# A change to a kernel

A Trainium2 kernel in raw Bass. Each change is traced through the code before it is run; then its result is given, and at the end why.

## The inputs

From the reference program:

~~~python
kernel_name = 'mk_flamingo_gated_d1_seqx_r4_c58f4e'
~~~

The reference program's inputs, by name, type and shape:

~~~text
x: float32 [4, 1024, 256]
ctx_1024: float32 [4, 77, 256]
mask_BxS2_ff1: float32 [4, 77]
g_xattn: float32 [1]
g_ffn: float32 [1]
L0_xattn_wq: float32 [256, 256]
L0_xattn_wk: float32 [256, 256]
L0_xattn_wv: float32 [256, 256]
L0_xattn_ln_gamma: float32 [256]
L0_xattn_ln_beta: float32 [256]
L0_xattn_dense_w: float32 [256, 256]
L0_xattn_dense_b: float32 [256]
L0_ffn_wqkv: float32 [2, 256, 1536]
L0_ffn_q_scale: float32 [2, 64]
L0_ffn_k_scale: float32 [2, 64]
L0_ffn_wo: float32 [2, 512, 256]
L0_ffn_ln_g: float32 [2, 256]
L0_ffn_ln_b: float32 [2, 256]
L0_ffn_w1: float32 [2, 256, 1364]
L0_ffn_b1: float32 [2, 1364]
L0_ffn_w2: float32 [2, 682, 256]
L0_ffn_b2: float32 [2, 256]
~~~

## The kernel

This version passes the check below. Parts that the changes do not touch are left out, as marked.

~~~python
from contextlib import ExitStack
import numpy as np
import concourse.bass as bass
from concourse import mybir
from concourse.alu_op_type import AluOpType as ALU
ACT = mybir.ActivationFunctionType
AX = mybir.AxisListType
F32 = mybir.dt.float32
BF16 = mybir.dt.bfloat16
F32R = mybir.dt.float32r
P = 128
D = 256
DC = D // P
NB, S = 4, 1024
WPB = S // P
NT = NB * WPB
G = 4
NG = NT // G
SLOTS = WPB + 1
CTX = 77
XH, XD = 16, 16
XHC = P // XD
KVC = P + XHC
# ... lines 24 to 35 left out
EPS5, EPS6 = 1e-5, 1e-6
def position_tables():
# ... lines 38 to 50 left out
    return np.ascontiguousarray(t4.reshape(WPB, P, 2, 2, HD).transpose(1, 0, 2, 3, 4))
# ... lines 52 to 66 left out
def program(nc, x, ctx_in, mask_in, g_xattn, g_ffn, wq, wk, wv, xg, xb, dw, db,
# ... lines 68 to 70 left out
    with ctx:
# ... lines 72 to 79 left out
        def sem(name):
            return ctx.enter_context(nc.semaphore(name))
        state = sb("state", [P, NB * SLOTS, D])
# ... lines 83 to 105 left out
        tab = sb("tab", [P, WPB, 2, 2, HD])
# ... lines 107 to 147 left out
        ps = [ctx.enter_context(nc.psum_tensor(f"ps{i}", [P, 512], F32)) for i in range(8)]
        xw = sb("xw", [P, DC, 3 * D], over="w1_hi")
        dw_sb = sb("dw_sb", [P, DC, D], over="w1_hi", skip=DC * 3 * D)
        gam_r = sb("gam_r", [P, D])
        bet_r = sb("bet_r", [P, D])
# ... lines 153 to 156 left out
        em = sb("em", [CTX, NB])
        blocks = sb("blocks", [P, DC, KVC])
        kvs = sb("kvs", [P, NB, DC, KVC], over="kH")
        cst = sb("cst", [P, 2 * G, 6])
        cmv = sb("cmv", [P, 2 * G, 2])
        cve = sb("cve", [P, 2 * G])
        crs = sb("crs", [P, 2 * G])
        eps_row = sb("eps_row", [P, D])
        mh8 = sb("mh8", [P, 2 * G])
        norms = ("lnx", "lnq", "lno0", "lno1", "lnf0", "lnf1")
# ... lines 167 to 170 left out
        kvh = sb("kvh", [CTX, NB, 2, D], over="vring")
        kp = sb("kp", [CTX, NB, D], over="sq")
        vp = sb("vp", [CTX, NB, DC, KVC], over="pT")
        zinv = sb("zinv", [P, G, XH])
        ctx_sb = sb("ctx_sb", [CTX, NB, D], over="hf")
        ctxT = sb("ctxT", [P, DC, NB, P], over="kL")
        xn = sb("xn", [P, G, D], over="probs")
        xnT = sb("xnT", [P, 2, DC, 2 * P], over="probs", skip=G * D)
        qn = sb("qn", [P, G, D], over="hf")
        reluT = sb("reluT", [P, DC, WPB, 2, S // 16], over="rot")
        qTs = sb("qTs", [P, DC, WPB, P], over="vring")
# ... lines 182 to 188 stand in the diff
        zeroed = sem("zeroed"); consts_set = sem("consts_set"); tanh_done = sem("tanh_done")
        folded = sem("folded")
        c_T = sem("c_T"); c_Tc = sem("c_Tc"); c_kv = sem("c_kv"); c_st = sem("c_st"); c_ag = sem("c_ag")
        c_ve = sem("c_ve"); c_rs = sem("c_rs"); c_norm = sem("c_norm"); c_aff = sem("c_aff")
        c_kvs = sem("c_kvs"); c_done = sem("c_done"); c_ones = sem("c_ones")
        L = {t: [sem(f"{t}_{w}") for w in ("stats", "moments", "var", "rstd", "normed")]
             for t in norms}
        x_ready = sem("x_ready")
        L["lnf0"][4] = L["lnf1"][4] = x_ready
        L["lno0"][4] = L["lno1"][4] = sem("lno_scaled")
        n_neg = {t: sem(f"{t}_neg") for t in ("lnx", "lnq")}; n_rs = {t: sem(f"{t}_inverse") for t in ("lnx", "lnq")}
        a_xb = sem("a_xb")
        a_xT = sem("a_xT"); a_xTc = sem("a_xTc"); a_q = sem("a_q"); a_qT = sem("a_qT")
        a_relu = sem("a_relu"); a_qp = sem("a_qp"); a_att = sem("a_att"); a_zd = sem("a_zd"); a_z = sem("a_z")
        a_an = sem("a_an"); a_aT = sem("a_aT"); a_aTc = sem("a_aTc"); a_y = sem("a_y"); a_yb = sem("a_yb")
        a_g = sem("a_g"); a_b = sem("a_b"); a_x1 = sem("a_x1")
        tab_sin = sem("tab_sin"); tab_ready = sem("tab_ready")
        hT_ps = sem("hT_ps"); hT_ready = sem("hT_ready"); proj_done = sem("proj_done"); v_ready = sem("v_ready")
        squared = sem("squared"); summed = sem("summed"); clipped = sem("clipped"); logged = sem("logged")
        guessed = sem("guessed"); newton = sem("newton"); rn_ready = sem("rn_ready"); q_prod = sem("q_prod")
        khat_ready = sem("khat_ready"); k_prod = sem("k_prod"); qkT_ps = sem("qkT_ps"); q_hi = sem("q_hi"); q_lo = sem("q_lo"); k_hi = sem("k_hi"); k_lo = sem("k_lo")
        scored = sem("scored"); maxed = sem("maxed"); bias_ready = sem("bias_ready"); exped = sem("exped")
        pT_ps = sem("pT_ps"); pT0_ready = sem("pT0_ready"); pT1_ready = sem("pT1_ready"); pTB_ready = sem("pTB_ready"); pv_done = sem("pv_done")
        linv_ready = sem("linv_ready"); on_ready = sem("on_ready"); oT_ps = sem("oT_ps"); oT_ready = sem("oT_ready")
        wo_done = sem("wo_done"); x_attn = sem("x_attn")
        f_st = sem("f_st"); f_mv = sem("f_mv"); f_ve = sem("f_ve"); f_rs = sem("f_rs"); f_hn = sem("f_hn")
        f_hT = sem("f_hT"); f_hTc = sem("f_hTc"); f_w1 = sem("f_w1"); f_gel = sem("f_gel"); f_hid = sem("f_hid")
        f_w2 = sem("f_w2"); f_x = sem("f_x")
        summed_out = sem("summed_out")
        attn_hi = sem("attn_hi"); attn_lo = sem("attn_lo")
        w1_rounded = sem("w1_rounded"); w1_split = sem("w1_split"); w2_rounded = sem("w2_rounded"); w2_split = sem("w2_split"); d_x1 = [sem("d_x1_0"), sem("d_x1_1")]; d_x1_back = sem("d_x1_back")
        hTlo_ready = sem("hTlo_ready"); oTlo_ready = sem("oTlo_ready")
        f_hnhi = sem("f_hnhi"); f_hnlo = sem("f_hnlo"); f_hidhi = sem("f_hidhi"); f_hidlo = sem("f_hidlo")
        block = ctx.enter_context(nc.Block())
        N_CONST = 15
        HALF_SPLIT = ((0, 0), (0, 1), (1, 0))
        def f32(ap):
            return ap.bitcast(F32)
        def slot(k, u):
            v = G * k + (k >> 1) + u + 1
            return v if isinstance(v, int) else v.with_bounds(min_val=1, max_val=NB * SLOTS - G + u)
        def attn_parts():
            return [tuple(w[:, :, i * INNER:(i + 1) * INNER] for w in (wqkv_in, *wqkv_s)) for i in range(3)]\
                + [(wo_in, *wo_s)]
        x_view = x.rearrange("b (w p) d -> p (b w) d", p=P)
# ... lines 234 to 243 stand in the diff
                sp.dma_start(r[:, :], v.partition_broadcast(P)).then_inc(d_const, 16)
            sp.dma_start(tanh_g[:, 0:1], g_xattn.partition_broadcast(P)).then_inc(d_const, 16)
            sp.dma_start(tanh_g[:, 1:2], g_ffn.partition_broadcast(P)).then_inc(d_const, 16)
            with nc.allow_non_contiguous_dma(reason="columns of small vectors"):
# ... lines 248 to 255 stand in the diff
                sp.dma_start(tab[:, :, :, :, :], tables_in).then_inc(d_attn_w, 16)
                sp.dma_start(qks[:, 0, :], q_scale[l].partition_broadcast(P)).then_inc(d_attn_w, 16)
                sp.dma_start(qks[:, 1, :], k_scale[l].partition_broadcast(P)).then_inc(d_attn_w, 16)
            def load_ffn_weights(l):
                sp.dma_start(w1_in, w1[l].rearrange("(c p) n -> p c n", p=P)).then_inc(d_ffn_w, 16)
                sp.dma_start(w2_in[0:MC, 0:NM - 1, :], w2[l][0:MC * (NM - 1), :].rearrange("(m p) n -> p m n", p=MC))\
                  .then_inc(d_ffn_w, 16)
                sp.dma_start(w2_in[0:MW[-1], NM - 1, :], w2[l][MC * (NM - 1):HID, :]).then_inc(d_ffn_w, 16)
                sp.dma_start(b2r[:, :], b2[l].partition_broadcast(P)).then_inc(d_ffn_w, 16)
                with nc.allow_non_contiguous_dma(reason="columns of small vectors"):
                    sp.dma_start(lnc[:, 0, :], ln_g[l].rearrange("(c p) -> p c", p=P)).then_inc(d_ffn_w, 16)
# ... lines 267 to 273 left out
            def load_shifted(dst, s, s_before, n, done):
                half = slice(P, D)
                sp.dma_start(dst[:, :, 0:P], state[:, bass.ds(s, n), 0:P]).then_inc(done, 16)
                sp.dma_start(dst[1:P - 1, :, half], state[0:P - 2, bass.ds(s, n), half]).then_inc(done, 16)
                sp.dma_start(dst[P - 1:P, :, half], state[P - 2:P - 1, bass.ds(s, n), half]).then_inc(done, 16)
                sp.dma_start(dst[0:1, :, half], state[P - 1:P, bass.ds(s_before, n), half]).then_inc(done, 16)
# ... lines 280 to 285 left out
            for l in range(LAYERS):
                with sp.Fori(l * NT, (l + 1) * NT, 2) as tile:
                    first = sp.snap((tile + (tile >> 3) + 1 - l * NB * SLOTS).with_bounds(min_val=1, max_val=NB * SLOTS - 2))
# ... lines 289 to 299 left out
                with sp.Fori(l * NT, (l + 1) * NT, G) as tile:
                    first = sp.snap((tile + (tile >> 3) + 1 - l * NB * SLOTS).with_bounds(min_val=1, max_val=NB * SLOTS - G))
# ... lines 302 to 314 left out
        def _(pool):
            pool.dma_start(mask_sb[:, :, :, :, :], masks_in).then_inc(d_small, 16)
            pool.dma_start(identb[:, :], ident_in).then_inc(d_small, 16)
# ... lines 318 to 320 left out
            pool.memset(eps_row[:, :], EPS6)
            pool.memset(mh8[:, :], -0.5).then_inc(consts_set, 1)
            pool.memset(state[:, :, :].rearrange("p (b s) d -> p b s d", b=NB)[:, :, 0, :], 0.0).then_inc(zeroed, 1)
            pool.wait_ge(consts_set, 1)
            pool.wait_ge(c_ve, 1)
            pool.tensor_tensor(crs[0:CTX, :], cve[0:CTX, :], mh8[0:CTX, :], ALU.pow).then_inc(c_rs, 1)
            def rstd(t, k):
                pool.wait_ge(L[t][2], k + 1)
                pool.tensor_tensor(crs_of[t][:, :], cve_of[t][:, :], mh8[:, 0:G], ALU.pow).then_inc(L[t][3], 1)
            def rstd_and_shift(t, k):
                pool.wait_ge(L[t][2], k + 1)
                pool.wait_ge(L[t][4], G * k)
                pool.tensor_tensor(crs_of[t][:, :], cve_of[t][:, :], mh8[:, 0:G], ALU.pow).then_inc(n_rs[t], 1)
                pool.tensor_tensor(cnm_of[t][:, :], cmv_of[t][:, :, 0], minus_one[:, :], ALU.mult).then_inc(n_neg[t], 1)
                pool.wait_ge(n_rs[t], k + 1)
                pool.wait_ge(n_neg[t], k + 1)
                pool.tensor_tensor(cnm_of[t][:, :], cnm_of[t][:, :], crs_of[t][:, :], ALU.mult).then_inc(L[t][3], 1)
            def add_beta(k):
                pool.wait_ge(folded, 1)
                for j in range(G):
# ... lines 341 to 357 stand in the diff
                    rstd_and_shift("lnx", k)
                    rstd_and_shift("lnq", k)
# ... lines 360 to 371 stand in the diff
            with pool.Fori(0, NB - 1) as b:
                sequence(b, True)
            sequence(NB - 1, False)
            for s in range(2):
                pool.wait_ge(d_x1[s], 16 * NB)
            with pool.Fori(0, LAYERS) as l:
                pool.wait_ge(x_ready, (l + 1) * NT)
                pool.tensor_tensor(fence[:, :], one[:, :], one[:, :], ALU.mult)
                for i in range(2):
                    pool.memset(f32(kH[:, i, :, G - 1, :]), 0.0).then_inc(rings_zeroed, 1)
                pool.memset(f32(kL[:, :, G - 1, :]), 0.0).then_inc(rings_zeroed, 1)
                pool.memset(vring[:, G - 1, :], 0.0).then_inc(rings_zeroed, 1)
                def rotate_keys(t, w):
# ... lines 385 to 387 left out
                    pool.tensor_tensor(rot[:, 1, 0, :].rearrange("p (h d) -> p h d", h=H), src,
                                       tab[:, bass.ds(w, 1), 1, 0, :].to_broadcast((P, H, HD)), ALU.mult)
                    dst = rot[:, 1, 1, :].rearrange("p (h a e) -> p h a e", h=H, a=2)
                    src = khat[:, :].rearrange("p (h a e) -> p h a e", h=H, a=2)
                    for a in range(2):
                        ins = pool.tensor_tensor(
                            dst[:, :, 1 - a, :], src[:, :, a, :],
                            tab[:, bass.ds(w, 1), 1, 1, a * 32:a * 32 + 32].to_broadcast((P, H, 32)), ALU.mult)
                    ins.then_inc(k_prod, 1)
                def split_w1(k):
# ... lines 398 to 400 left out
                    pool.tensor_tensor(w1_hi[:, piece], w1_flat[:, piece], one[:, 0:1].to_broadcast((P, width)), ALU.mult)\
                        .then_inc(w1_rounded, 1)
                    pool.wait_ge(w1_rounded, l * PIECES + k + 1)
                    pool.tensor_tensor(fence[:, :], one[:, :], one[:, :], ALU.mult)
                    pool.tensor_tensor(w1_lo[:, piece], w1_flat[:, piece], f32(w1_hi[:, piece]), ALU.subtract)\
                        .then_inc(w1_split, 1)
                def split_w2():
                    parts = ((slice(0, MC), slice(0, NM - 1)), (slice(0, MW[-1]), slice(NM - 1, NM)))
                    for rows, m in parts:
                        width = (m.stop - m.start) * D
                        pool.tensor_tensor(w2_s[0][rows, m, :].rearrange("p m n -> p (m n)"),
                                           w2_in[rows, m, :].rearrange("p m n -> p (m n)"),
                                           one[rows, 0:1].to_broadcast((rows.stop, width)), ALU.mult).then_inc(w2_rounded, 1)
                    for i, (rows, m) in enumerate(parts):
                        pool.wait_ge(w2_rounded, 2 * l + i + 1)
                        pool.tensor_tensor(w2_s[1][rows, m, :], w2_in[rows, m, :], f32(w2_s[0][rows, m, :]),
                                           ALU.subtract).then_inc(w2_split, 1)
                pool.wait_ge(tab_ready, l + 1)
                rotate_keys(l * NT, 0)
                with pool.Fori(0, NG - 1) as k:
                    for u in range(G):
                        rotate_keys(l * NT + G * k + u + 1, (G * k + u + 1) & (WPB - 1))
# ... lines 423 to 426 left out
                for u in range(G - 1):
                    rotate_keys(l * NT + G * (NG - 1) + u + 1, (G * (NG - 1) + u + 1) % WPB)
# ... lines 429 to 431 left out
                def add_b2(g):
                    for j in range(G):
                        pool.wait_ge(f_x, l * NT + G * g + j + 1)
                        tile = state[:, bass.ds(slot(g, j), 1), :].rearrange("p a d -> p (a d)")
                        pool.tensor_tensor(tile, tile, b2r[:, :], ALU.add).then_inc(x_ready, 1)
                def split_hnT(g):
                    for c in range(DC):
                        pool.wait_ge(f_hnhi, (l * NG + g) * DC + c + 1)
                        pool.tensor_tensor(hnTl[:, c, :], hnT[:, c, :], f32(hnTh[:, c, :]), ALU.subtract)\
                            .then_inc(f_hnlo, 1)
                def split_hid(g, nxt):
                    for m in range(NM):
                        pool.wait_ge(f_hidhi, (l * NG + g) * NM + m + 1)
                        pool.tensor_tensor(hidl[0:MW[m], m, :], hid[0:MW[m], m, :], f32(hidh[0:MW[m], m, :]),
                                           ALU.subtract).then_inc(f_hidlo, 1)
# ... lines 447 to 457 left out
        def _(act):
            act.wait_ge(d_const, 16 * N_CONST)
            act.activation(tanh_g[:, :], tanh_g[:, :], ACT.Tanh).then_inc(tanh_done, 1)
            for b in range(NB):
                act.wait_ge(c_T, b + 1)
                act.activation(ctxT[:, :, b, 0:CTX], ps[b][:, 0:D].rearrange("p (c t) -> p c t", c=DC)[:, :, 0:CTX],
                               ACT.Copy).then_inc(c_Tc, 1)
# ... lines 465 to 469 left out
            def x_in(k):
                normalise("lnx", k, lambda j: state[:, bass.ds(slot(k, j), 1), :].rearrange("p a d -> p (a d)"), xn)
# ... lines 472 to 475 left out
            def q_in(k):
                normalise("lnq", k, lambda j: ps[2 + j // 2][:, (j % 2) * D:(j % 2 + 1) * D], qn)
            def q_out(k, s):
                for i in range(2):
                    act.wait_ge(a_qT, 2 * k + i + 1)
                    a0 = (2 * s + i) * 2 * P // 16
                    for c in range(DC):
                        act.activation(reluT[:, c, :, :, a0:a0 + 2 * P // 16],
                                       ps[i][:, c * D:(c + 1) * D].rearrange("p (a i m) -> p m i a", i=2, m=WPB),
                                       ACT.Relu, bias=xgc[:, 1, c:c + 1], scale=xgc[:, 0, c:c + 1]).then_inc(a_relu, 1)
            for k in range(2):
                x_in(k)
                q_in(k)
                q_out(k, k)
            def sequence(b, nxt):
# ... lines 491 to 503 stand in the diff
                    q_out(k + 1, 1)
            with act.Fori(0, NB - 1) as b:
                sequence(b, True)
            sequence(NB - 1, False)
            with act.Fori(0, LAYERS) as l:
                act.preload_act_table_set("natural_log_exp_and_others")
                act.wait_ge(d_attn_w, (l + 1) * 16 * 5)
                for loaded, hi, _ in attn_parts():
                    act.activation(hi, loaded, ACT.Copy).then_inc(attn_hi, 1)
                def copy_hT(t):
# ... lines 514 to 617 left out
                gelus(NG - 1)
        @block.tensor
        def _(pe):
            pe.wait_ge(d_const, 16 * N_CONST)
            for b in range(NB):
                for c in range(DC):
                    mm = pe.transpose(ps[b][:, c * P:c * P + CTX], ctx_sb[:, b, c * P:(c + 1) * P], ident[0:CTX, 0:CTX])
                mm.then_inc(c_T, 1)
            for b in range(NB):
                pe.wait_ge(c_Tc, b + 1)
                for c in range(DC):
# ... lines 629 to 641 stand in the diff
                    for jj in range(2):
                        pe.wait_ge(L["lnx"][4], G * k + 2 * i + jj + 1)
                        for c in range(DC):
                            mm = pe.transpose(ps[i][:, c * D + jj * P:c * D + (jj + 1) * P],
                                              xn[:, 2 * i + jj, c * P:(c + 1) * P], ident[:, :])
                    mm.then_inc(a_xT, 1)
            def queries(k):
                for i in range(2):
                    pe.wait_ge(L["lnq"][4], G * k)
                    pe.wait_ge(a_xTc, 2 * k + i + 1)
                    for jj in range(2):
                        for c in range(DC):
                            mm = pe.matmul(ps[2 + i][:, jj * D:(jj + 1) * D], xnT[:, i, c, jj * P:(jj + 1) * P],
                                           xw[:, c, 0:D], start=(c == 0), stop=(c == DC - 1))
                    mm.then_inc(a_q, 1)
            def transposes_q(k):
                for i in range(2):
                    for jj in range(2):
                        pe.wait_ge(L["lnq"][4], G * k + 2 * i + jj + 1)
                        for c in range(DC):
                            mm = pe.transpose(ps[i][:, c * D + jj * P:c * D + (jj + 1) * P],
                                              qn[:, 2 * i + jj, c * P:(c + 1) * P], ident[:, :])
                    mm.then_inc(a_qT, 1)
# ... lines 665 to 671 stand in the diff
                        mm = pe.matmul(ps[4 + j][:, c * KVC:(c + 1) * KVC], qTs[:, c, m, :],
                                       kvs[:, bass.ds(b, 1), c, :].rearrange("p a n -> p (a n)"),
                                       start=True, stop=True)
                    mm.then_inc(a_att, 1)
            def transposes_att(b):
                pe.wait_ge(a_an, WPB * b + WPB)
                for h in range(XH):
                    mm = pe.transpose(ps[4 + h // 4][:, h % 4 * P:(h % 4 + 1) * P],
                                      att[:, h, :, :].rearrange("p m e -> p (m e)"), ident[:, :])
                    if h % 4 == 3:
                        mm.then_inc(a_aT, 1)
            def dense(b, s):
                for j in range(G):
                    t = s * G + j
                    pe.wait_ge(a_aTc, 4 * b + (2 * s + 2 if j < 2 else max(t // 2, 2 * s + 1) + 1))
                    for c in range(DC):
                        mm = pe.matmul(ps[4 + t // 2][:, (t % 2) * D:(t % 2 + 1) * D], attT[:, c, t * P:(t + 1) * P],
# ... lines 689 to 698 stand in the diff
                attend(b, 0)
                if nxt:
                    transposes_x(k)
                attend(b, 1)
# ... lines 703 to 714 stand in the diff
            with pe.Fori(0, NB - 1) as b:
                sequence(b, True)
            sequence(NB - 1, False)
            pe.wait_ge(d_small, 32)
            with pe.Fori(0, LAYERS) as l:
                def project(t):
                    pe.wait_ge(hTlo_ready, t + 1)
                    for i in (1, 0, 2):
                        for c in range(DC):
                            for n, (a, b) in enumerate(HALF_SPLIT):
                                mm = pe.matmul(ps[4 + i][:, :], hT[:, a, c, :],
# ... lines 726 to 728 left out
                def transpose_qk(t):
                    for i, ready in enumerate((q_prod, k_prod)):
# ... lines 731 to 786 left out
                def project_out(t):
                    pe.wait_ge(oTlo_ready, t + 1)
                    for hp in range(HP):
                        for n, (a, b) in enumerate(HALF_SPLIT):
# ... lines 791 to 850 left out
                def expand(g):
                    base = (l * NG + g)
                    for m in range(NM):
                        pe.wait_ge(f_hnlo, base * DC + DC)
                        pe.wait_ge(f_hid, base * NM + (m - 1 if m else 0))
                        for a, off in ((0, HID), (1, 0)):
                            bank = ps[2 + 2 * (m % 2) + a]
                            for c in range(DC):
                                cols = slice(off + m * MC, off + m * MC + MW[m])
                                for n, (i, j) in enumerate(HALF_SPLIT):
# ... lines 861 to 864 left out
                def contract(g):
                    for pair in range(G // 2):
                        for chunks in (range(NM - 1), (NM - 1,)):
                            pe.wait_ge(f_hidlo, (l * NG + g) * NM + chunks[-1] + 1)
                            for j in (2 * pair, 2 * pair + 1):
                                if chunks[0] == 0:
                                    pe.wait_ge(f_x, l * NT + G * g + (j - 1 if pair else 0))
                                for m in chunks:
                                    for n, (a, b) in enumerate(HALF_SPLIT):
# ... lines 874 to 890 left out
        def _(dve):
            dve.wait_ge(d_const, 16 * N_CONST)
            dve.memset(half_log[:, :], 0.5 * float(np.log(LN_SCALE))).then_inc(c_ones, 1)
            dve.memset(vp[:, :, :, P:KVC], 1.0).then_inc(c_ones, 1)
            dve.wait_ge(tanh_done, 1)
            dve.tensor_scalar(gT[:, :], gam_r[:, :], tanh_g[:, 0:1], None, ALU.mult)
            dve.tensor_scalar(bT[:, :], bet_r[:, :], tanh_g[:, 0:1], None, ALU.mult).then_inc(folded, 1)
            for b in range(NB):
                dve.wait_ge(c_kv, b + 1)
                for i in range(2):
                    dve.bn_stats(cst[0:CTX, 2 * b + i, :], ps[4 + b][0:CTX, i * D:(i + 1) * D]).then_inc(c_st, 1)
            dve.wait_ge(c_st, 2 * NB)
            for n in range(2 * NB):
# ... lines 904 to 936 stand in the diff
                dve.wait_ge(rs, k)
                dve.memset(var[:, 0:2], eps).then_inc(ag, 1)
                for j in range(G):
                    dve.bn_stats(cst_of[t][:, j, :], src(j)).then_inc(st, 1)
                dve.wait_ge(st, G * k + G)
                dve.memset(var[:, 2:G], eps).then_inc(ag, 1)
                for j in range(G):
                    dve.bn_aggr(mv[:, j, :], cst_of[t][:, j, :]).then_inc(ag, 1)
                dve.wait_ge(ag, (G + 2) * (k + 1))
                dve.tensor_tensor(var[:, :], mv[:, :, 1], var[:, :], ALU.add).then_inc(ve, 1)
# ... lines 947 to 953 stand in the diff
                stats("lnq", k, lambda j: ps[2 + j // 2][:, (j % 2) * D:(j % 2 + 1) * D], EPS6)
            def divide(b, s):
                for j in range(G):
                    n = WPB * b + G * s + j
                    dve.wait_ge(a_att, n + 1)
                    heads = ps[4 + j][:, 0:DC * KVC].rearrange("p (c n) -> p c n", c=DC)
                    z = zinv[:, j, :].rearrange("p (c h) -> p c h", c=DC)
                    dve.tensor_scalar(z, heads[:, :, P:KVC], EPS6, None, ALU.add).then_inc(a_zd, 1)
                    dve.wait_ge(a_zd, n + 1)
                    dve.reciprocal(zinv[:, j, :], zinv[:, j, :]).then_inc(a_z, 1)
                    dve.wait_ge(a_z, n + 1)
                    for c in range(DC):
                        ins = dve.tensor_tensor(
                            att[:, c * XHC:(c + 1) * XHC, s * G + j, :],
# ... lines 968 to 973 stand in the diff
                for j in range(G):
                    t = s * G + j
                    dve.wait_ge(a_y, 4 * b + t // 2 + 1)
                    dve.tensor_tensor(yx[s][:, j, :], ps[4 + t // 2][:, (t % 2) * D:(t % 2 + 1) * D], db_r[:, :], ALU.add)\
                       .then_inc(a_yb, 1)
                dve.wait_ge(a_yb, WPB * b + s * G + G)
                stats(f"lno{s}", b, lambda j: yx[s][:, j, :], EPS6)
            def residual(b, s):
                t = f"lno{s}"
                dve.wait_ge(L[t][3], b + 1)
                for j in range(G):
                    dve.scalar_tensor_tensor(out=yx[s][:, j, :], in0=yx[s][:, j, :], scalar=cmv_of[t][:, j, 0:1],
                                             in1=gT[:, :], op0=ALU.subtract, op1=ALU.mult).then_inc(L[t][4], 1)
                for j in range(G):
                    dve.wait_ge(L[t][4], WPB * b + s * G + j + 1)
                    dve.wait_ge(a_xb, WPB * b + WPB)
                    dve.scalar_tensor_tensor(out=yx[s][:, j, :], in0=yx[s][:, j, :], scalar=crs_of[t][:, j:j + 1],
                                             in1=x_tile(2 * b + s, j), op0=ALU.mult, op1=ALU.add).then_inc(a_x1, 1)
                dve.wait_ge(a_x1, WPB * b + s * G + G)
                stats(f"lnf{s}", b, lambda j: yx[s][:, j, :], EPS5)
            def inner_input(b, s):
                t = f"lnf{s}"
                dve.wait_ge(L[t][3], b + 1)
# ... lines 997 to 1007 stand in the diff
                divide(b, 1)
                if nxt:
# ... lines 1010 to 1020 stand in the diff
                sequence(b, True)
            sequence(NB - 1, False)
            with dve.Fori(0, LAYERS) as l:
                t0 = l * NT
                for i, (loaded, hi, lo) in enumerate(attn_parts()):
                    dve.wait_ge(attn_hi, 4 * l + i + 1)
                    dve.tensor_tensor(lo, loaded, f32(hi), ALU.subtract).then_inc(attn_lo, 1)
                dve.wait_ge(d_attn_w, (l + 1) * 16 * 5)
                for i in range(2):
                    for a in range(2):
                        ins = dve.tensor_tensor(tab[:, :, i, a, :], tab[:, :, i, a, :],
                                                qks[:, i:i + 1, :].to_broadcast((P, WPB, HD)), ALU.mult)
# ... lines 1033 to 1035 left out
                def split_hT(t):
                    dve.wait_ge(hT_ready, t + 1)
                    dve.tensor_tensor(hT[:, 1, :, :], ps[6][:, 0:D].rearrange("p (c t) -> p c t", c=DC),
                                      f32(hT[:, 0, :, :]), ALU.subtract).then_inc(hTlo_ready, 1)
                def split_oT(t):
                    dve.wait_ge(oT_ready, t + 1)
                    dve.tensor_tensor(oT[:, 1, :, :], ps[7][:, :].rearrange("p (h t) -> p h t", h=HP),
                                      f32(oT[:, 0, :, :]), ALU.subtract).then_inc(oTlo_ready, 1)
                def sum_squares(t, n):
                    cols = slice(n * H, n * H + H)
                    dve.wait_ge(squared, 2 * t + n + 1)
                    dve.tensor_reduce(ssum[:, cols], sq[:, n, :].rearrange("p (h d) -> p h d", h=H), AX.X, ALU.add)\
# ... lines 1048 to 1050 left out
                def rotate_queries(t, w):
# ... lines 1052 to 1054 left out
                    dve.tensor_tensor(rot[:, 0, 0, :].rearrange("p (h d) -> p h d", h=H),
                                      src.rearrange("p (h d) -> p h d", h=H),
                                      tab[:, bass.ds(w, 1), 0, 0, :].to_broadcast((P, H, HD)), ALU.mult)
                    dst = rot[:, 0, 1, :].rearrange("p (h a e) -> p h a e", h=H, a=2)
                    src = src.rearrange("p (h a e) -> p h a e", h=H, a=2)
                    for a in range(2):
                        ins = dve.tensor_tensor(
                            dst[:, :, 1 - a, :], src[:, :, a, :],
                            tab[:, bass.ds(w, 1), 0, 1, a * 32:a * 32 + 32].to_broadcast((P, H, 32)), ALU.mult)
                    ins.then_inc(q_prod, 1)
                def refine_rsqrt(t, u, n):
                    cols = slice(n * H, n * H + H)
                    dve.wait_ge(guessed, 2 * t + n + 1)
                    dve.tensor_tensor(ya[:, cols], y0[:, cols], y0[:, cols], ALU.mult).then_inc(newton, 1)
                    dve.wait_ge(newton, 7 * t + 3 * n + 1)
                    dve.scalar_tensor_tensor(out=yb[:, cols], in0=ya[:, cols], scalar=-0.5, in1=ssum[:, cols],
                                             op0=ALU.mult, op1=ALU.mult).then_inc(newton, 1)
                    dve.wait_ge(newton, 7 * t + 3 * n + 2)
                    dve.scalar_tensor_tensor(out=rn[:, u % 2, cols], in0=yb[:, cols], scalar=1.5, in1=y0[:, cols],
                                             op0=ALU.add, op1=ALU.mult).then_inc(newton, 1)
                    if n:
                        dve.wait_ge(newton, 7 * t + 6)
                        dve.tensor_scalar(rn[:, u % 2, cols], rn[:, u % 2, cols], 8.0, None, ALU.mult).then_inc(newton, 1)
                def normalise_keys(t, u):
                    dve.wait_ge(newton, 7 * t + 3)
                    dve.wait_ge(k_prod, t)
                    dve.tensor_tensor(khat[:, :].rearrange("p (h d) -> p h d", h=H),
                                      ps[5][:, :].rearrange("p (h d) -> p h d", h=H),
                                      rn[:, u % 2, 0:H].unsqueeze(2).to_broadcast((P, H, HD)), ALU.mult)\
                       .then_inc(khat_ready, 1)
                def split_qk(t, u):
                    for i in range(2):
                        own, other = (slice(HD * j, HD * j + HD) for j in (i, 1 - i))
                        dve.wait_ge(q_hi, 2 * t + i + 1)
                        dve.tensor_tensor(qS[other, i, :, :], ps[4][own, :].rearrange("p (h t) -> p h t", h=HP),
                                          f32(qS[own, i, :, :]), ALU.subtract).then_inc(q_lo, 1)
                    for i in range(2):
                        own = slice(HD * i, HD * i + HD)
                        dve.wait_ge(k_hi, 4 * t + 2 * i + 2)
                        dve.tensor_tensor(kL[own, :, u, :], ps[5][own, :].rearrange("p (h t) -> p h t", h=HP),
                                          f32(kH[own, i, :, u, :]), ALU.subtract).then_inc(k_lo, 1)
                def row_max(t, u, a, nxt=False):
                    for i in range(2):
# ... lines 1098 to 1105 left out
                        dve.tensor_tensor(negmax[:, u % 2, heads], rowmax[:, u % 2, heads],
                                          rn[:, u % 2, H + heads.start:H + heads.stop:2], ALU.mult).then_inc(bias_ready, 1)
# ... lines 1108 to 1112 left out
                def add_to_state(t, s):
                    dve.wait_ge(wo_done, t + 1)
                    tile = state[:, bass.ds(s, 1), :].rearrange("p a d -> p (a d)")
                    dve.tensor_tensor(tile, ps[6][:, 0:D], tile, ALU.add).then_inc(x_attn, 1)
                def normalise_o(t, u):
# ... lines 1118 to 1121 left out
                    dve.tensor_tensor(onorm[:, :].rearrange("p (h d) -> p h d", h=H),
                                      ps[7][:, :].rearrange("p (h d) -> p h d", h=H),
                                      linv[:, :].unsqueeze(2).to_broadcast((P, H, HD)), ALU.mult).then_inc(on_ready, 1)
# ... lines 1125 to 1153 left out
                for u in range(G):
                    step(t0 + u, u, (u + 1) % WPB, slot(0, u - 1), True, u > 0)
                with dve.Fori(1, NG - 1) as k:
                    for u in range(G):
                        s_prev = slot(k, u - 1) if u else slot(k - 1, G - 1)
                        step(t0 + G * k + u, u, (G * k + u + 1) & (WPB - 1), s_prev, True, True)
                for u in range(G):
                    s_prev = slot(NG - 1, u - 1) if u else slot(NG - 2, G - 1)
                    step(t0 + G * (NG - 1) + u, u, (G * (NG - 1) + u + 1) % WPB, s_prev, u < G - 1, True)
                normalise_o(t0 + NT - 1, G - 1)
                split_oT(t0 + NT - 1)
                add_to_state(t0 + NT - 1, slot(NG - 1, G - 1))
                def group_stats(g):
# ... lines 1167 to 1175 left out
                    dve.tensor_tensor(fve[:, :], fmv[:, :, 1], fve[:, :], ALU.add).then_inc(f_ve, 1)
                def group_apply(g):
# ... lines 1178 to 1180 left out
                    for j in range(G):
                        dve.tensor_scalar(hn[:, j, :], hf[:, j, :], fmv[:, j, 0:1], frs[:, j:j + 1],
                                          ALU.subtract, ALU.mult).then_inc(f_hn, 1)
# ... lines 1184 to 1187 left out
                def gate(g, nxt):
                    base = l * NG + g
                    for m in range(NM):
# ... lines 1191 to 1193 left out
                        dve.scalar_tensor_tensor(out=hid[0:MW[m], m, :], in0=ps[3 + 2 * (m % 2)][0:MW[m], :],
                                                 scalar=b1c[0:MW[m], 0, m:m + 1], in1=gel[0:MW[m], m % 2, :],
                                                 op0=ALU.add, op1=ALU.mult).then_inc(f_hid, 1)
# ... lines 1197 to 1202 left out
                def add_group(g):
                    for j in range(G):
                        dve.wait_ge(f_w2, l * NT + G * g + j + 1)
                        tile = state[:, bass.ds(slot(g, j), 1), :].rearrange("p a d -> p (a d)")
                        dve.tensor_tensor(tile, ps[6 + j % 2][:, 0:D], tile, ALU.add).then_inc(f_x, 1)
# ... lines 1208 to 1217 left out
            with dve.Fori(0, NG) as g:
                dve.wait_ge(x_ready, LAYERS * NT + G * g + G)
                dve.wait_ge(d_x1_back, 16 * NG)
                s = slot(g, 0)
                dve.scalar_tensor_tensor(out=x1[:, bass.ds(G * g, G), :], in0=state[:, bass.ds(s, G), :],
                                         scalar=tanh_g[:, 1:2], in1=x1[:, bass.ds(G * g, G), :],
                                         op0=ALU.mult, op1=ALU.add).then_inc(summed_out, 1)
# ... lines 1225 to 1228 left out
def kernel(**inputs):
# ... lines 1230 to 1243 left out
    out = nc.dram_tensor("out_dram", (NB, S, D), F32, kind="ExternalOutput").ap()
# ... lines 1245 to 1247 left out
~~~

## The check

Each version is built for the chip and then run in the instruction-level simulator with its race detector on. The run must end, and the outputs must be finite and agree with the reference within bounds. A version can fail by a data race, a semaphore race, a deadlock, NaN or inf, wrong values, a read of memory that it has not written, or a refusal by the build. The simulator fills memory that was never written with NaN and refuses most reads of bytes that still belong to an earlier tile.

## Change 1, to the kernel above

~~~diff
--- before.py
+++ after.py
@@ -182,7 +182,7 @@
         att = sb("att", [P, XH, WPB, XD], over="pT")
         attT = sb("attT", [P, DC, S], over="kH", skip=2048)
         yx = [sb("yx0", [P, G, D], over="kL"), sb("yx1", [P, G, D], over="kL", skip=G * D)]
-        d_const = sem("d_const"); d_x = sem("d_x"); d_small = sem("d_small")
+        d_const = sem("d_const"); d_x = sem("d_x"); d_x_first = [sem("d_x_0"), sem("d_x_1")]; d_small = sem("d_small")
         d_attn_w = sem("d_attn_w"); d_ffn_w = sem("d_ffn_w"); d_hs = sem("d_hs"); d_hf = sem("d_hf")
         d_out = sem("d_out")
         rings_zeroed = sem("rings_zeroed")
@@ -234,10 +234,15 @@
         out_view = out.rearrange("b (w p) d -> p (b w) d", p=P)
         @block.sync
         def _(sp):
+            def load_x(k):
+                sp.dma_start(state[:, slot(k, 0):slot(k, 0) + G, :], x_view[:, k * G:(k + 1) * G, :])\
+                  .then_inc(d_x_first[k] if k < 2 else d_x, 16)
             sp.dma_start(ctx_sb[:, :, :], ctx_in.rearrange("b p d -> p b d")).then_inc(d_const, 16)
             sp.dma_start(ident[:, :], ident_in).then_inc(d_const, 16)
             for i, w in enumerate((wq, wk, wv)):
                 sp.dma_start(xw[:, :, i * D:(i + 1) * D], w.rearrange("(c p) n -> p c n", p=P)).then_inc(d_const, 16)
+            for k in range(2):
+                load_x(k)
             sp.dma_start(dw_sb[:, :, :], dw.rearrange("(c p) n -> p c n", p=P)).then_inc(d_const, 16)
             sp.dma_start(blocks[:, :, :], blocks_in).then_inc(d_const, 16)
             for r, v in ((gam_r, xg), (bet_r, xb), (db_r, db)):
@@ -248,8 +253,8 @@
                 sp.dma_start(xgc[:, 0, :], xg.rearrange("(c p) -> p c", p=P)).then_inc(d_const, 16)
                 sp.dma_start(xgc[:, 1, :], xb.rearrange("(c p) -> p c", p=P)).then_inc(d_const, 16)
                 sp.dma_start(em[:, :], mask_in.rearrange("b p -> p b")).then_inc(d_const, 16)
-            for k in range(NG):
-                sp.dma_start(state[:, slot(k, 0):slot(k, 0) + G, :], x_view[:, k * G:(k + 1) * G, :]).then_inc(d_x, 16)
+            for k in range(2, NG):
+                load_x(k)
             def load_attn_weights(l):
                 sp.dma_start(wqkv_in, wqkv[l].rearrange("(c p) n -> p c n", p=P)).then_inc(d_attn_w, 16)
                 sp.dma_start(wo_in, wo[l].rearrange("(c p) n -> p c n", p=P)).then_inc(d_attn_w, 16)
@@ -341,17 +346,10 @@
                     pool.wait_ge(L["lnx"][4], G * k + j + 1)
                     tile = state[:, bass.ds(slot(k, j), 1), :].rearrange("p a d -> p (a d)")
                     pool.tensor_tensor(tile, tile, bT[:, :], ALU.add).then_inc(a_xb, 1)
-            def add_eps(b):
-                for m in range(WPB):
-                    pool.wait_ge(a_relu, WPB * b + WPB)
-                    pool.wait_ge(a_att, WPB * b)
-                    pool.tensor_tensor(qTs[:, :, m, :], reluT[:, :, m, :, :].rearrange("p c i a -> p c (i a)"),
-                                       eps_row[:, :].rearrange("p (c t) -> p c t", c=DC), ALU.add).then_inc(a_qp, 1)
             for k in range(2):
                 rstd_and_shift("lnx", k)
                 rstd_and_shift("lnq", k)
                 add_beta(k)
-            add_eps(0)
             def sequence(b, nxt):
                 k = 2 * b + 2
                 if nxt:
@@ -360,12 +358,10 @@
                     rstd_and_shift("lnx", k + 1)
                     add_beta(k)
                 rstd("lno0", b)
+                rstd("lno1", b)
+                rstd("lnf0", b)
                 if nxt:
                     rstd_and_shift("lnq", k + 1)
-                rstd("lno1", b)
-                if nxt:
-                    add_eps(b + 1)
-                rstd("lnf0", b)
                 rstd("lnf1", b)
                 if nxt:
                     add_beta(k + 1)
@@ -491,13 +487,13 @@
                 k = 2 * b + 2
                 if nxt:
                     x_in(k)
-                    q_in(k)
                 for n in range(4):
                     act.wait_ge(a_aT, 4 * b + n + 1)
                     act.activation(attT[:, :, n * 2 * P:(n + 1) * 2 * P].rearrange("p i (h a) -> p i h a", h=4),
                                    ps[4 + n][:, :].rearrange("p (h i a) -> p i h a", h=4, i=2), ACT.Copy)\
                        .then_inc(a_aTc, 1)
                 if nxt:
+                    q_in(k)
                     q_out(k, 0)
                     x_in(k + 1)
                     q_in(k + 1)
@@ -629,13 +625,13 @@
                     mm = pe.matmul(ps[4 + b][0:CTX, :], ctxT[:, c, b, 0:CTX], xw[:, c, D:3 * D],
                                    start=(c == 0), stop=(c == DC - 1))
                 mm.then_inc(c_kv, 1)
-            for b in range(NB):
-                pe.wait_ge(c_aff, 2 * b + 2)
-                for c in range(DC):
-                    mm = pe.matmul(ps[b][:, c * KVC:(c + 1) * KVC], kp[:, b, c * P:(c + 1) * P], vp[:, b, c, :],
-                                   start=True, stop=True)
-                mm.then_inc(c_kvs, 1)
-            pe.wait_ge(c_done, NB)
+            def key_values():
+                for b in range(NB):
+                    pe.wait_ge(c_aff, 2 * b + 2)
+                    for c in range(DC):
+                        mm = pe.matmul(ps[4 + b][:, c * KVC:(c + 1) * KVC], kp[:, b, c * P:(c + 1) * P], vp[:, b, c, :],
+                                       start=True, stop=True)
+                    mm.then_inc(c_kvs, 1)
             def transposes_x(k):
                 for i in range(2):
                     pe.wait_ge(a_relu, 4 * k)
@@ -665,7 +661,7 @@
             def attend(b, s):
                 for j in range(G):
                     m = s * G + j
-                    pe.wait_ge(a_qp, WPB * b + m + 1)
+                    pe.wait_ge(a_qp, 2 * b + s + 1)
                     if s:
                         pe.wait_ge(a_an, WPB * b + j + 1)
                     for c in range(DC):
@@ -689,10 +685,14 @@
                                        dw_sb[:, c, :], start=(c == 0), stop=(c == DC - 1))
                     if j % 2:
                         mm.then_inc(a_y, 1)
+            pe.wait_ge(c_Tc, NB)
             for k in range(2):
                 transposes_x(k)
                 queries(k)
+                if k == 0:
+                    key_values()
                 transposes_q(k)
+            pe.wait_ge(c_done, NB)
             def sequence(b, nxt):
                 k = 2 * b + 2
                 pe.wait_ge(a_yb, WPB * b)
@@ -703,12 +703,12 @@
                 if nxt:
                     queries(k)
                 transposes_att(b)
+                dense(b, 0)
                 if nxt:
                     transposes_q(k)
-                dense(b, 0)
+                dense(b, 1)
                 if nxt:
                     transposes_x(k + 1)
-                dense(b, 1)
                 if nxt:
                     queries(k + 1)
                     transposes_q(k + 1)
@@ -904,33 +904,6 @@
                 dve.bn_aggr(cmv[0:CTX, n, :], cst[0:CTX, n, :]).then_inc(c_ag, 1)
             dve.wait_ge(c_ag, 2 * NB)
             dve.tensor_scalar(cve[0:CTX, :], cmv[0:CTX, :, 1], EPS6, None, ALU.add).then_inc(c_ve, 1)
-            dve.wait_ge(c_rs, 1)
-            for b in range(NB):
-                for i in range(2):
-                    n = 2 * b + i
-                    dve.tensor_scalar(kvh[:, b, i, :], ps[4 + b][0:CTX, i * D:(i + 1) * D], cmv[0:CTX, n, 0:1],
-                                      crs[0:CTX, n:n + 1], ALU.subtract, ALU.mult).then_inc(c_norm, 1)
-            halves = [kvh[:, b, i, :] for b in range(NB) for i in range(2)]
-            N2 = 2 * NB
-            for n, r in enumerate(halves):
-                dve.wait_ge(c_norm, N2)
-                dve.tensor_tensor(r, r, gam_r[0:CTX, :], ALU.mult).then_inc(c_norm, 1)
-            for n, r in enumerate(halves):
-                dve.wait_ge(c_norm, 2 * N2)
-                dve.tensor_tensor(r, r, bet_r[0:CTX, :], ALU.add).then_inc(c_norm, 1)
-            for b in range(NB):
-                dve.wait_ge(c_norm, 3 * N2)
-                dve.tensor_scalar(kvh[:, b, 0, :], kvh[:, b, 0, :], 0.0, EPS6, ALU.max, ALU.add).then_inc(c_norm, 1)
-            for b in range(NB):
-                dve.wait_ge(c_norm, 3 * N2 + NB)
-                dve.tensor_scalar(kp[:, b, :], kvh[:, b, 0, :], em[:, b:b + 1], None, ALU.mult).then_inc(c_aff, 1)
-                dve.wait_ge(c_ones, 2)
-                dve.tensor_scalar(vp[:, b, :, 0:P], kvh[:, b, 1, :].rearrange("p (c e) -> p c e", c=DC),
-                                  em[:, b:b + 1], None, ALU.mult).then_inc(c_aff, 1)
-            for b in range(NB):
-                dve.wait_ge(c_kvs, b + 1)
-                dve.tensor_tensor(kvs[:, b, :, :], ps[b][:, 0:DC * KVC].rearrange("p (c n) -> p c n", c=DC),
-                                  blocks[:, :, :], ALU.mult).then_inc(c_done, 1)
             def stats(t, k, src, eps):
                 st, ag, ve, rs, done = L[t]
                 mv, var = cmv_of[t], cve_of[t]
@@ -947,7 +920,10 @@
             def x_tile(k, j):
                 return state[:, bass.ds(slot(k, j), 1), :].rearrange("p a d -> p (a d)")
             def x_stats(k):
-                dve.wait_ge(d_x, 16 * NG)
+                if isinstance(k, int) and k < 2:
+                    dve.wait_ge(d_x_first[k], 16)
+                else:
+                    dve.wait_ge(d_x, 16 * (NG - 2))
                 stats("lnx", k, lambda j: x_tile(k, j), EPS5)
             def q_stats(k):
                 dve.wait_ge(a_q, 2 * k + 2)
@@ -968,6 +944,13 @@
                             heads[:, c, 0:P].rearrange("p (h e) -> p h e", h=XHC),
                             z[:, c, :].unsqueeze(2).to_broadcast((P, XHC, XD)), ALU.mult)
                     ins.then_inc(a_an, 1)
+            def add_eps(b):
+                for s in range(2):
+                    dve.wait_ge(a_relu, WPB * b + WPB)
+                    dve.wait_ge(a_att, WPB * b)
+                    dve.tensor_scalar(qTs[:, :, G * s:G * s + G, :],
+                                      reluT[:, :, G * s:G * s + G, :, :].rearrange("p c m i a -> p c m (i a)"),
+                                      EPS6, None, ALU.add).then_inc(a_qp, 1)
             def y_stats(b, s):
                 dve.wait_ge(d_x1[s], 16 * b)
                 dve.wait_ge(x_ready, WPB * b)
@@ -997,11 +980,44 @@
                 for j in range(G):
                     dve.tensor_scalar(x_tile(2 * b + s, j), yx[s][:, j, :], cmv_of[t][:, j, 0:1], crs_of[t][:, j:j + 1],
                                       ALU.subtract, ALU.mult).then_inc(x_ready, 1)
-            for k in range(2):
-                x_stats(k)
-                q_stats(k)
+            def context_features():
+                dve.wait_ge(c_rs, 1)
+                for b in range(NB):
+                    for i in range(2):
+                        n = 2 * b + i
+                        dve.tensor_scalar(kvh[:, b, i, :], ps[4 + b][0:CTX, i * D:(i + 1) * D], cmv[0:CTX, n, 0:1],
+                                          crs[0:CTX, n:n + 1], ALU.subtract, ALU.mult).then_inc(c_norm, 1)
+                halves = [kvh[:, b, i, :] for b in range(NB) for i in range(2)]
+                N2 = 2 * NB
+                for n, r in enumerate(halves):
+                    dve.wait_ge(c_norm, N2)
+                    dve.tensor_tensor(r, r, gam_r[0:CTX, :], ALU.mult).then_inc(c_norm, 1)
+                for n, r in enumerate(halves):
+                    dve.wait_ge(c_norm, 2 * N2)
+                    dve.tensor_tensor(r, r, bet_r[0:CTX, :], ALU.add).then_inc(c_norm, 1)
+                for b in range(NB):
+                    dve.wait_ge(c_norm, 3 * N2)
+                    dve.tensor_scalar(kvh[:, b, 0, :], kvh[:, b, 0, :], 0.0, EPS6, ALU.max, ALU.add).then_inc(c_norm, 1)
+                for b in range(NB):
+                    dve.wait_ge(c_norm, 3 * N2 + NB)
+                    dve.tensor_scalar(kp[:, b, :], kvh[:, b, 0, :], em[:, b:b + 1], None, ALU.mult).then_inc(c_aff, 1)
+                    dve.wait_ge(c_ones, 2)
+                    dve.tensor_scalar(vp[:, b, :, 0:P], kvh[:, b, 1, :].rearrange("p (c e) -> p c e", c=DC),
+                                      em[:, b:b + 1], None, ALU.mult).then_inc(c_aff, 1)
+            def mask_key_values():
+                for b in range(NB):
+                    dve.wait_ge(c_kvs, b + 1)
+                    dve.tensor_tensor(kvs[:, b, :, :], ps[4 + b][:, 0:DC * KVC].rearrange("p (c n) -> p c n", c=DC),
+                                      blocks[:, :, :], ALU.mult).then_inc(c_done, 1)
+            x_stats(0)
+            context_features()
+            q_stats(0)
+            x_stats(1)
+            mask_key_values()
+            q_stats(1)
             def sequence(b, nxt):
                 k = 2 * b + 2
+                add_eps(b)
                 if nxt:
                     x_stats(k)
                 divide(b, 0)
@@ -1010,11 +1026,11 @@
                     q_stats(k)
                     x_stats(k + 1)
                 y_stats(b, 0)
+                y_stats(b, 1)
+                residual(b, 0)
                 if nxt:
                     q_stats(k + 1)
-                y_stats(b, 1)
-                for s in range(2):
-                    residual(b, s)
+                residual(b, 1)
                 for s in range(2):
                     inner_input(b, s)
             with dve.Fori(0, NB - 1) as b:
~~~

### Trace

1. The diff, hunk by hunk.
 - Semaphores: `d_x_first` adds two.
 - SP: `load_x(k)`; groups 0 and 1 load early on their own semaphores, groups 2 to 7 on `d_x`.
 - Pool: `add_eps` leaves; `rstd("lno1")` and `rstd("lnf0")` move ahead of lnq k+1.
 - ACT: `q_in(k)` moves behind the `attT` copies.
 - PE: `key_values()` uses `ps[4 + b]` and follows `queries(0)`; `attend` waits `a_qp` at `2 * b + s + 1`; the `c_done` wait moves; the `dense` calls move.
 - DVE: context work becomes `context_features` and `mask_key_values`; `x_stats` splits its wait; `add_eps` arrives; `y_stats(b, 1)`, `residual` and `q_stats(k + 1)` are reordered.

2. Input loads. Is any group read before its data? NT = 32, NG = 8. `slot(0,0)` = 1 and `slot(1,0)` = 5, so the early loads fill slots 1 to 4 and 5 to 8; `slot(2,0)` = 10. Pool's zeroing touches slots 0, 9, 18, 27, disjoint from these. `x_stats(0)` and `x_stats(1)` wait 16 on their own semaphores with one DMA each. In the loops k is a register expression, so the branch is `d_x >= 16 * 6 = 96`, the full sum of six DMAs. No partial count of a shared semaphore is used, which the Trainium skill's DMA page warns against. ACT and Pool read `state` only behind the lnx chain that DVE starts. `d_const` still gets 15 DMAs. Printed lines show no other waiter on `d_x`; some SP lines are left out.

3. PE start. Can `transposes_x(0)` and `queries(0)` overwrite banks 0 to 3 too early? They held the context transposes, read by ACT with `c_Tc`. The new `pe.wait_ge(c_Tc, NB)` covers all four reads. `key_values` no longer uses banks 0 to 3.

4. Banks 4 to 7. `key_values` overwrites the context projections there. Their readers are `bn_stats` (awaited through `c_st`) and the eight normalising reads of `context_features`, each counted on `c_norm`. DVE waits `c_norm >= 8` before any later step, and `c_aff` comes after. PE's wait `c_aff >= 2b + 2` therefore follows every old read. `mask_key_values` reads bank 4+b behind `c_kvs >= b + 1`; the first `attend` writes these banks behind `c_done >= 4`, placed before `sequence`.

5. Shared memory of the prologue.
 - `qn` and `ctx_sb` share hf: ACT has waited `c_T` for all b before writing `qn`.
 - `qTs` and `kvh` share vring: the writer is now DVE itself, and its `a_relu >= 8` wait depends on PE's `transposes_q(1)`, which follows `key_values` and hence `c_aff` = 8.
 - `att` and `vp` share pT: `att` is written after `a_att`, after PE read `vp`.
 - `kvs` holds 4*2*136 = 1088 elements, below attT's skip of 2048.
 - `yx` and `ctxT` share kL: `yx` waits on `a_y`, long after PE consumed `ctxT`.
 - Lines defining `cst_of`, `cmv_of`, `crs_of` are left out, so nothing is claimed on their storage.

6. Prologue deadlock? DVE runs x_stats(0), context_features, q_stats(0), x_stats(1), mask, q_stats(1). Pool sets `c_rs` first, and `c_ve` precedes `x_stats(0)`, so `context_features` is fed. PE runs x(0), queries(0), key_values, q(0). key_values needs `c_aff`, issued before `q_stats(0)`; `q_stats(0)` needs `a_q >= 2`, issued before key_values. ACT's q_in(0) then feeds transposes_q(0). mask needs `c_kvs`, already issued. Every chain moves forward.

7. `add_eps` on DVE. Each half covers m = 0..3 or 4..7; output `[P,2,4,128]`, input regrouped as `(i a)` = 2*64 = 128, contiguous. Both are SBUF operands, three free dims at most, with two immediates or fewer; the old value EPS6 is the same. Counts: two per batch, so attend(0,0) waits 1, attend(0,1) 2, attend(3,1) 8. Old `qTs` reads are closed by `a_att >= 8b`.
 Can ACT overwrite `reluT` before DVE read it? `q_out(k, 0)` waits `a_qT` from `transposes_q(k)`, which PE issues after `attend(b, 1)` waited `2b + 2`. TensorE matmuls complete in program order per the Trainium skill's tensor page, so that chain orders the read first. `eps_row` merely goes unread.

8. Middle trip, b = 1, k = 4. DVE add_eps(1) waits `a_relu >= 16`: q_out(0..3) yield 4 each, 16. PE attend(1,0), then transposes_x(4) needs `a_relu >= 16`, met. ACT x_in(4) copies on `a_xT`, then takes attT copies on `a_aT`, which need queries(4) (fed by `a_xTc`, and lnq at 16) and DVE's divides. No dependence on q_in(4) precedes transposes_att, so ACT's new order does not block it.
 dense(1,0) waits `a_aTc >= 6`, covering columns t = 0..3 and the reads of banks 4 and 5. transposes_q(4) needs q_in(4): DVE q_stats(4), then Pool lnq 4, both ahead of the lno work. dense(1,1) waits 8, so ACT has left banks 6 and 7.

9. Tail order. DVE: y0, y1, residual 0 (lnf0 stats), q_stats(5), residual 1 (lnf1), inner. Pool: lno0, lno1, lnf0, lnq 5, lnf1, add_beta(5). Is there a cycle? y1 depends on dense(1,1), not on Pool lno0. Residual 0 needs lno0's rstd; its `a_xb >= 16` comes from add_beta(0..3), finished in the previous Pool trip. q_stats(5) needs queries(5), which needs x_in(5), whose Pool rstd comes before lno0, and transposes_x(5), which needs `a_relu >= 20` from q_out(4). All precede. The Pool and DVE orders match line by line.

10. Reused statistics. `stats` waits `rs >= k`, and Pool has by then read the variance. lno0 and lno1 have separate tags; residual's reads of `cmv_of` are closed by DVE's own waits on `lno_scaled`, and its reads of `crs_of` precede the next batch's stats on DVE, and Pool's rewrite needs those stats. `lno_scaled` increments run s=0 then s=1, matching `WPB*b + s*G + j + 1`; `a_yb` and `a_x1` keep that order too. yx0 and yx1 are separate, so earlier y1 touches nothing of residual 0.

11. Last trip, b = 3: no next work. PE runs attend, transposes_att, dense 0, dense 1; `a_yb >= 24` at its start is met by three batches. ACT copies attT only. `add_eps(3)` waits `a_relu >= 32`, eight q_outs. Semaphores total about 145.

12. Forecast. No fault follows from the printed lines. The riskiest new access is `key_values` overwriting banks 4 to 7, closed by `pe.wait_ge(c_aff, 2 * b + 2)` behind the `c_norm` waits, then `pe.wait_ge(c_done, NB)`. Left over is the unprinted storage of the statistics tiles. A pass is expected.

Verdict before the run: it passes the check (chance of passing: 86 in 100).

### Result

The version passed the check.

## Why change 1 passed

A near version failed with a semaphore race:

~~~text
SemaphoreRace: DVE (I-5472) waits for semaphore $101 d_x >= 48, which can be met by SP (I-192) (incremented it to 48) and also by SP (I-197) (incremented it to 128): on hardware the wait may pass after either.
~~~

From that version to this one:

~~~diff
--- before.py
+++ after.py
@@ -183,5 +183,5 @@
         attT = sb("attT", [P, DC, S], over="kH", skip=2048)
         yx = [sb("yx0", [P, G, D], over="kL"), sb("yx1", [P, G, D], over="kL", skip=G * D)]
-        d_const = sem("d_const"); d_x = sem("d_x"); d_small = sem("d_small")
+        d_const = sem("d_const"); d_x = sem("d_x"); d_x_first = [sem("d_x_0"), sem("d_x_1")]; d_small = sem("d_small")
         d_attn_w = sem("d_attn_w"); d_ffn_w = sem("d_ffn_w"); d_hs = sem("d_hs"); d_hf = sem("d_hf")
         d_out = sem("d_out")
@@ -236,5 +236,6 @@
         def _(sp):
             def load_x(k):
-                sp.dma_start(state[:, slot(k, 0):slot(k, 0) + G, :], x_view[:, k * G:(k + 1) * G, :]).then_inc(d_x, 16)
+                sp.dma_start(state[:, slot(k, 0):slot(k, 0) + G, :], x_view[:, k * G:(k + 1) * G, :])\
+                  .then_inc(d_x_first[k] if k < 2 else d_x, 16)
             sp.dma_start(ctx_sb[:, :, :], ctx_in.rearrange("b p d -> p b d")).then_inc(d_const, 16)
             sp.dma_start(ident[:, :], ident_in).then_inc(d_const, 16)
@@ -920,5 +921,8 @@
                 return state[:, bass.ds(slot(k, j), 1), :].rearrange("p a d -> p (a d)")
             def x_stats(k):
-                dve.wait_ge(d_x, 16 * (k + 1))
+                if isinstance(k, int) and k < 2:
+                    dve.wait_ge(d_x_first[k], 16)
+                else:
+                    dve.wait_ge(d_x, 16 * (NG - 2))
                 stats("lnx", k, lambda j: x_tile(k, j), EPS5)
             def q_stats(k):
~~~

The easiest place to break was the waits of `x_stats` for the input loads. The near version kept one semaphore: every load incremented `d_x`, and DVE waited `dve.wait_ge(d_x, 16 * (k + 1))`. The message shows a wait for `d_x >= 48`, the value for k = 2, while eight loads raise the semaphore to 128 and nothing orders the later ones behind the wait or behind the increments that it counts. SP's increment to 48 or the one to 128 can meet it.

The Trainium skill's DMA page gives the chip's reason: a DMA's 16 engines finish independently, so two DMAs in flight on one semaphore can fill a count before the earlier data has landed. The wait could then pass with slots of `state` not yet written.

Here `.then_inc(d_x_first[k] if k < 2 else d_x, 16)` gives groups 0 and 1 a semaphore each, met only by a full 16. The rest wait `dve.wait_ge(d_x, 16 * (NG - 2))`, which is 96, the total of six DMAs, so no partial count is awaited.

The other risk, `key_values` writing banks 4 to 7, is held by `pe.wait_ge(c_aff, 2 * b + 2)` behind DVE's `c_norm` waits.

The trace in hindsight. The forecast was right. Step 2 decided it: one DMA per early semaphore, and 96 as the full sum of six, which is exactly what the near version lacked. Step 4 closes the bank reuse.

Step 9 is loose in "The Pool and DVE orders match line by line": DVE runs residual 0, whose `stats` is lnf0, before `q_stats(k + 1)`, and Pool agrees there, but Pool's `add_beta(k)` and `add_beta(k + 1)` have no DVE counterpart; the match holds for the rstd calls only.

Step 10 rested on left-out lines for the statistics tiles, as step 5 admits; the pass settles that doubt for the simulator only. The semaphore total in step 11, "about 145", holds: the printed `sem(` calls, with the two of `d_x_first`, make 145.

To carry over. When a change starts compute before all DMAs on a shared semaphore have landed, check that each wait is for the full total of that semaphore, or is on a semaphore that only the awaited DMA increments, or has every increment that it does not count ordered after it or after the increments that it counts.
